# A change to a kernel

A Trainium2 kernel in raw Bass. Each change is traced through the code before it is run; then its result is given, and at the end why.

## The inputs

From the reference program:

~~~python
kernel_name = 'mk_xattn_ffn_d2_seqx_r8_37a8e2'
~~~

The reference program's inputs, by name, type and shape:

~~~text
x: float32 [16, 56, 256]
ctx_1024: float32 [16, 1500, 128]
L0_xattn_Wq: float32 [256, 256]
L0_xattn_bq: float32 [256]
L0_xattn_Wk: float32 [128, 256]
L0_xattn_bk: float32 [256]
L0_xattn_Wv: float32 [128, 256]
L0_xattn_bv: float32 [256]
L0_xattn_Wkv_dca: float32 [128, 512]
L0_xattn_bkv_dca: float32 [512]
L0_xattn_qn_w: float32 [16]
L0_xattn_qn_b: float32 [16]
L0_xattn_kn_w: float32 [16]
L0_xattn_kn_b: float32 [16]
L0_xattn_kn_dca_w: float32 [16]
L0_xattn_kn_dca_b: float32 [16]
L0_xattn_Wo: float32 [256, 256]
L0_xattn_bo: float32 [256]
L0_ffn_input_ids: int32 [4, 128]
L0_ffn_gate_w: float32 [16, 256]
L0_ffn_gate_b: float32 [16]
L0_ffn_W1: float32 [16, 176, 256]
L0_ffn_W3: float32 [16, 176, 256]
L0_ffn_W2: float32 [16, 256, 176]
L0_ffn_Ws1: float32 [176, 256]
L0_ffn_Ws3: float32 [176, 256]
L0_ffn_Ws2: float32 [256, 176]
L1_xattn_Wq: float32 [256, 2048]
L1_xattn_Wk: float32 [128, 2048]
L1_xattn_Wv: float32 [128, 2048]
L1_xattn_Wo: float32 [2048, 256]
L1_xattn_gq: float32 [128]
L1_xattn_gk: float32 [128]
L1_ffn_w_gate: float32 [832, 256]
L1_ffn_w_up: float32 [832, 256]
L1_ffn_w_down: float32 [256, 832]
~~~

## The kernel

This version passes the check below. Parts that the changes do not touch are left out, as marked.

~~~python
from contextlib import ExitStack
import numpy as np
import concourse.bass as bass
# ... lines 4 to 9 stand in the diff
ACT = mybir.ActivationFunctionType
X = mybir.AxisListType.X
P = 128
B, NQ, D = 16, 56, 256
C, H = 128, 16
HQ = H * NQ
HALF = HQ // 2
SEQ, DCA = 1500, 16
NK = 12
TT = 2 * NQ
NT = B // 2
T = B * NQ
HD0, HD1 = D // H, 128
E, CAP, FF = 16, 128, 176
FI = 832
FT = 7
LASTF = FI - 6 * P
KR1 = SEQ - (NK - 1) * P
KR0 = KR1 - DCA
RING = 4
MAGIC = 12582912.0
class Shared:
    pass
# ... lines 33 to 49 stand in the diff
        kd = wd[:, :].rearrange("p (h d) -> p h d", h=H)
        bkd = g.bkdrow[0:1, :].rearrange("p (h d) -> p h d", h=H)
# ... lines 52 to 58 stand in the diff
            sp.dma_start(wall[:, 2048:2304], g.a["L0_Wk"]).then_inc(w_in, 16)
# ... lines 60 to 90 stand in the diff
                    pe.matmul(slot[2][0:DCA, 512:768], g.ones[0:1, 0:DCA], g.bkdrow[0:1, :],
                              start=False, stop=True).then_inc(dca_prod, 1)
        @block.scalar
        def _(act):
# ... lines 95 to 116 stand in the diff
            heads_of = [(km, k0, P), (bkm, bk0, 1), (kmd, kd, P), (bkmd, bkd, 1)]
            for mean, w, _ in heads_of:
                dve.tensor_reduce(mean[:, :], w, X, ALU.add).then_inc(cent, 1)
            dve.memset(g.rk[:, :, :, :], 1.0).then_inc(cent, 1)
            dve.wait_ge(cent, 5)
# ... lines 122 to 154 stand in the diff
        st, mv, rs = sb("st", [TT, NT, 6]), sb("mv", [TT, NT, 2]), sb("rs", [TT, NT])
        ps = [ctx.enter_context(nc.psum_tensor(f"{name}_ps{i}", [P, 512], F32)) for i in range(4)]
        stats, std, xn_ready = g.sem(f"{name}_stats"), g.sem(f"{name}_std"), g.sem(f"{name}_xn_ready")
        tr, copied = g.sem(f"{name}_tr"), g.sem(f"{name}_copied")
        block = ctx.enter_context(nc.Block())
        @block.vector
        def _(dve):
            for t in range(NT):
                dve.bn_stats(st[:, t, :], g.x[:, t, :]).then_inc(stats, 1)
            dve.wait_ge(stats, NT)
            for t in range(NT):
                dve.bn_aggr(mv[:, t, :], st[:, t, :]).then_inc(stats, 1)
            dve.wait_ge(stats, 2 * NT)
            dve.tensor_scalar(rs[:, :], mv[:, :, 1], 1e-5, None, ALU.add).then_inc(std, 1)
            dve.wait_ge(std, 2)
            dve.reciprocal(rs[:, :], rs[:, :]).then_inc(std, 1)
            dve.wait_ge(std, 3)
            for t in range(NT):
                dve.tensor_scalar(g.xn[:, t, :], g.x[:, t, :], mv[:, t, 0:1], rs[:, t:t + 1],
                                  ALU.subtract, ALU.mult).then_inc(xn_ready, 1)
            for n in range(0, 4, 2):
                dve.wait_ge(tr, n + 1)
                dve.tensor_copy(g.xnT[:, n // 2, 0:HALF], ps[n][:, 0:HALF]).then_inc(copied, 1)
        @block.scalar
        def _(act):
            act.wait_ge(std, 1)
            act.activation(rs[:, :], rs[:, :], ACT.Sqrt).then_inc(std, 1)
            for n in range(1, 4, 2):
                act.wait_ge(tr, n + 1)
                act.activation(g.xnT[:, n // 2, HALF:T], ps[n][:, 0:HALF], ACT.Copy).then_inc(copied, 1)
        @block.tensor
        def _(pe):
            for n in range(4):
                k, half = n // 2, n % 2
                pe.wait_ge(xn_ready, 4 * half + 4)
                for t in range(4):
                    mm = pe.transpose(ps[n][:, t * TT:(t + 1) * TT],
                                      g.xn[:, 4 * half + t, k * P:(k + 1) * P], g.ident[0:TT, 0:TT])
                mm.then_inc(tr, 1)
def phase_queries(nc, g, layer):
    with ExitStack() as ctx:
        sb = lambda n, s, d=F32: ctx.enter_context(nc.sbuf_tensor(f"q{layer}_{n}", s, d))
        groups = H if layer else 2
        wq = [sb(f"wq{i}", [P, 2, P]) for i in range(2)]
        qT, sq, rq = sb("qT", [P, T]), sb("sq", [P, T]), sb("rq", [P, T])
        qn = [sb(f"qn{i}", [P, T]) for i in range(2)]
        ps = [ctx.enter_context(nc.psum_tensor(f"q{layer}_ps{i}", [P, 2, 512], F32)) for i in range(4)]
        S = lambda n: g.sem(f"q{layer}_{n}")
        if layer:
            wk = [sb(f"wk{i}", [P, C]) for i in range(2)]
            wks = [sb(f"wks{i}", [P, C]) for i in range(2)]
            scale = sb("scale", [P, 3])
            qout = [sb(f"qout{i}", [P, T]) for i in range(2)]
            w_in = [S("w_in0"), S("w_in1")]
# ... lines 209 to 216 left out
            def _(sp):
                with nc.allow_non_contiguous_dma(reason="columns of 128 scales"):
                    sp.dma_start(scale[:, 0:1], g.a["gq"]).then_inc(sc_in, 16)
                    sp.dma_start(scale[:, 1:2], g.a["gk"]).then_inc(sc_in, 16)
                def load(h, i):
                    sp.dma_start(wq[i][:, :, :], g.a["L1_Wq"][h]).then_inc(w_in[i], 16)
                    sp.dma_start(wk[i][:, :], g.a["L1_WkT"][h]).then_inc(w_in[i], 16)
                for i in range(2):
                    load(i, i)
                def store(h, i):
                    sp.wait_ge(out_copied, h + 1)
                    sp.dma_start(g.qdram[1][:, :, bass.ds(h * NQ, NQ)].rearrange("b c q -> c b q"),
                                 qout[i][:, :].rearrange("c (b q) -> c b q", b=B)).then_inc(out_free[i], 16)
                with sp.Fori(0, H // 2 - 1) as u:
                    for i in range(2):
                        store(2 * u + i, i)
                        load(2 * u + i + 2, i)
                for i in range(2):
                    store(H - 2 + i, i)
                for i in range(2):
                    sp.wait_ge(out_free[i], 16 * (H // 2))
            @block.tensor
            def _(pe):
                with pe.Fori(0, H // 2) as u:
                    for i in range(2):
                        h = 2 * u + i
                        pe.wait_ge(w_in[i], 32 * u + 32)
                        pe.wait_ge(qc_ready, h)
                        for half in range(2):
                            for k in range(2):
                                mm = pe.matmul(pq[:, half, 0:HALF], wq[i][:, k, :],
                                               g.xnT[:, k, half * HALF:(half + 1) * HALF],
                                               start=(k == 0), stop=(k == 1))
                        mm.then_inc(q_ready, 1)
                        pe.wait_ge(sq_ready, h + 1)
                        for half in range(2):
                            mm = pe.matmul(psum[:, half, 0:HALF], g.ones[:, :],
                                           sq[:, half * HALF:(half + 1) * HALF], start=True, stop=True)
                        mm.then_inc(sum_ready, 1)
                        pe.wait_ge(qn_ready, h + 1)
                        pe.wait_ge(wk_ready, h + 1)
                        pe.wait_ge(out_copied, h)
                        for half in range(2):
                            mm = pe.matmul(pout[i][:, half, 0:HALF], wks[i][:, :],
                                           qn[i][:, half * HALF:(half + 1) * HALF], start=True, stop=True)
                        mm.then_inc(out_ready, 1)
            @block.scalar
            def _(act):
                with act.Fori(0, H // 2) as u:
                    for i in range(2):
                        h = 2 * u + i
                        act.wait_ge(qc_ready, h + 1)
                        act.wait_ge(sum_ready, h)
                        act.activation(sq[:, :], qT[:, :], ACT.Square).then_inc(sq_ready, 1)
                        act.wait_ge(rq_steps, 3 * h + 1)
                        act.activation(rq[:, :], rq[:, :], ACT.Sqrt).then_inc(rq_steps, 1)
            @block.vector
            def _(dve):
                dve.wait_ge(sc_in, 32)
                dve.tensor_scalar(scale[:, 2:3], scale[:, 0:1], scale[:, 1:2], HD1 ** -0.5,
                                  ALU.mult, ALU.mult).then_inc(sc_ready, 1)
                dve.wait_ge(sc_ready, 1)
                with dve.Fori(0, H // 2) as u:
                    for i in range(2):
                        h = 2 * u + i
                        dve.wait_ge(w_in[i], 32 * u + 32)
# ... lines 283 to 287 left out
                        dve.tensor_scalar(v2(rq), psum[:, :, 0:HALF], 1.0 / HD1, 1e-5, ALU.mult, ALU.add)\
                           .then_inc(rq_steps, 1)
                        dve.wait_ge(rq_steps, 3 * h + 2)
                        dve.reciprocal(rq[:, :], rq[:, :]).then_inc(rq_steps, 1)
# ... lines 292 to 300 left out
        wqa = sb("wqa", [P, 2, D])
        cols = sb("cols", [P, 2, 5])
# ... lines 303 to 313 left out
        block = ctx.enter_context(nc.Block())
# ... lines 315 to 317 left out
        def _(sp):
            sp.dma_start(wk_in[:, :, :, :], g.a["k0T"]).then_inc(in_done, 16)
            sp.dma_start(wqa[:, :, :], g.a["L0_Wq"]).then_inc(in_done, 16)
            sp.dma_start(cols[:, :, :], g.a["cols0"]).then_inc(in_done, 16)
            def store(v, h, m2, i, u):
                sp.wait_ge(copied, m2 + 1)
                sp.dma_start(g.qdram[2 * v][:, :, bass.ds(h * NQ, NQ)].rearrange("b c q -> c b q"),
                             qout[i][:, :].rearrange("c (b q) -> c b q", b=B)).then_inc(stored[i], 16)
            for r in range(4):
                v, half = r // 2, r % 2
                with sp.Fori(0, 4) as u:
                    for i in range(2):
                        store(v, half * 8 + 2 * u + i, r * 8 + 2 * u + i, i, u)
            for n in range(3):
                sp.dma_start(g.bdram[:, n, :].rearrange("b (h q) -> h b q", h=H),
                             parts[:, n, :].rearrange("h (b q) -> h b q", b=B)).then_inc(b_stored, 16)
            sp.dma_start(g.bdram_d.rearrange("b (h q) -> h b q", h=H),
                         bt[:, 1, :].rearrange("h (b q) -> h b q", b=B)).then_inc(b_stored, 16)
            sp.wait_ge(b_stored, 64)
            for i in range(2):
                sp.wait_ge(stored[i], 16 * NL // 2)
        @block.tensor
        def _(pe):
# ... lines 341 to 369 left out
            for r in range(4):
                with pe.Fori(0, 4) as u:
# ... lines 372 to 380 left out
        def _(act):
            for half in range(2):
                act.wait_ge(dve_done, 3 + 6 * half)
                act.activation(sq[:, :], qc[:, :], ACT.Square).then_inc(act_done, 1)
                act.wait_ge(dve_done, 4 + 6 * half)
                act.activation(rq[:, :], rq[:, :], ACT.Sqrt).then_inc(act_done, 1)
        @block.vector
        def _(dve):
# ... lines 389 to 394 left out
            for half in range(2):
                d0 = 6 * half
                dve.wait_ge(pe_done, 2 + 3 * half)
                dve.tensor_scalar(v2(qa), ps[0][:, :, 0:HALF], cols[:, half, 0:1], None, ALU.add)\
# ... lines 399 to 402 left out
                dve.tensor_scalar(v2(rq), ps[2][:, :, 0:HALF], 1.0 / HD0, 1e-6, ALU.mult, ALU.add)\
                   .then_inc(dve_done, 1)
                dve.wait_ge(act_done, 2 + 2 * half)
                dve.reciprocal(rq[:, :], rq[:, :]).then_inc(dve_done, 1)
# ... lines 407 to 409 left out
                dve.tensor_scalar(qs[half][:, :], qc[:, :], cols[:, half, 1:2], cols[:, half, 2:3],
                                  ALU.mult, ALU.add).then_inc(dve_done, 1)
            for v in range(2):
                for half in range(2):
                    ins = dve.tensor_scalar(mkw[:, v, half, :], g.hmask[:, :], cols[:, half, 3 + v:4 + v],
                                            HD0 ** -0.5, ALU.mult, ALU.mult)
# ... lines 416 to 428 left out
            for n in range(3):
                dve.tensor_copy(parts[:, n, :], bt[:, 0, :]).then_inc(b_ready, 1)
                dve.wait_ge(b_ready, 4 + 2 * n)
                dve.tensor_tensor(bt[:, 0, :], bt[:, 0, :], parts[:, n, :], ALU.subtract).then_inc(b_ready, 1)
                dve.wait_ge(b_ready, 5 + 2 * n)
            for r in range(4):
                v, half = r // 2, r % 2
                with dve.Fori(0, 4) as u:
# ... lines 437 to 443 left out
def phase_attention(nc, g, kind):
    nk = 1 if kind == 2 else NK
    rows = lambda j: DCA if kind == 2 else P if j < NK - 1 else (KR1 if kind == 1 else KR0)
    first = SEQ - DCA if kind == 2 else 0
    ncol = DCA if kind == 2 else SEQ
    rp = DCA if kind == 2 else P
    qd, od = g.qdram[kind], g.odram[kind]
    with ExitStack() as ctx:
        sb = lambda n, s, d=F32: ctx.enter_context(nc.sbuf_tensor(f"a{kind}_{n}", s, d))
        two = lambda n, s, d=F32: [sb(f"{n}{i}", s, d) for i in range(2)]
        yT, y1, Q = two("yT", [P, ncol]), two("y1", [rp, nk, C + 1]), two("Q", [P, HQ])
        bias = two("bias", [3, HQ], BF16) if kind == 0 else two("biasd", [1, HQ])
        ones3 = sb("ones3", [3, P], BF16)
        S = two("S", [rp, nk, HQ])
        mx, mb = sb("mx", [P, HQ]), sb("mb", [rp, HQ])
        mcol, diag = sb("mcol", [P, FT]), sb("diag", [P, FT, P])
        rden, on, oT = sb("rden", [P, FT]), sb("on", [P, FT, C]), sb("oT", [P, HQ])
# ... lines 461 to 463 left out
        N = lambda n: g.sem(f"a{kind}_{n}")
        yT_in, y_in, one_set = [N("yT_in0"), N("yT_in1")], [N("y_in0"), N("y_in1")], N("one_set")
# ... lines 466 to 470 left out
        block = ctx.enter_context(nc.Block())
# ... lines 472 to 476 left out
        def steps(eng, step):
            step(0, 0, 0, True, False, False)
            step(1, 0, 1, True, True, False)
            with eng.Fori(0, (B - 2) // 2) as u:
                for i in range(2):
                    step(2 * u + 2 + i, u + 1, i, True, True, True)
            step(B, B // 2, 0, False, True, True)
            step(B + 1, B // 2, 1, False, False, True)
        @block.sync
        def _(sp):
            def load(b, i):
                sp.dma_start(yT[i][:, :], g.a["ctxT"][b, :, first:SEQ]).then_inc(yT_in[i], 16)
                sp.dma_start(Q[i][:, :], qd[b]).then_inc(yT_in[i], 16)
                if kind == 0:
                    sp.dma_start(bias[i][:, :], g.bdram[b]).then_inc(yT_in[i], 16)
                if kind == 2:
                    sp.dma_start(bias[i][:, :], g.bdram_d[bass.ds(b, 1), :]).then_inc(yT_in[i], 16)
            def load_y(b, i):
                n = rows(nk - 1)
                if kind != 2:
                    sp.dma_start(y1[i][:, 0:NK - 1, 0:C],
                                 g.a["ctx"][b, 0:(NK - 1) * P, :].rearrange("(j p) c -> p j c", p=P)).then_inc(y_in[i], 16)
                r0 = first + (nk - 1) * P
                sp.dma_start(y1[i][0:n, nk - 1, 0:C], g.a["ctx"][b, r0:r0 + n, :]).then_inc(y_in[i], 16)
# ... lines 501 to 504 left out
            with sp.Fori(0, (B - 2) // 2) as u:
# ... lines 506 to 511 left out
            sp.wait_ge(stored, 16 * B)
# ... lines 513 to 515 left out
        def _(pe):
            def step(b, pair, i, front, back, out):
                def scores(j):
                    n = rows(j)
                    for half in range(2):
# ... lines 521 to 529 left out
                        cols = slice(half * HALF, (half + 1) * HALF)
                        mm = pe.matmul(ring[r][0:n, 0:HALF], yT[i][:, j * P:j * P + n], Q[i][:, cols],
                                       start=True, stop=(kind == 1))
                        if kind != 1:
                            one = ones3[:, 0:n] if kind == 0 else g.ones[0:1, 0:n]
                            mm = pe.matmul(ring[r][0:n, 0:HALF], one, bias[i][:, cols], start=False, stop=True)
# ... lines 536 to 547 left out
                def transposes_out():
                    pe.wait_ge(on_ready, 3 * (b - 1))
                    for k, (lo, hi) in enumerate(TI):
                        if k == 0:
                            pe.wait_ge(mT_taken, 2 * min(b, B) if is_int(b) else 2 * b)
# ... lines 553 to 558 left out
                if front:
                    pe.wait_ge(yT_in[i], (pair + 1) * LW)
# ... lines 561 to 572 left out
                if front:
# ... lines 574 to 586 left out
                    for half in range(2):
                        r = (USES * i + SC + half) % RING
                        mm = pe.matmul(ring[r][0:rp, 0:HALF], g.ones[:, 0:rp],
# ... lines 590 to 594 left out
        def _(dve):
            dve.memset(ones3[:, :], 1.0).then_inc(one_set, 1)
# ... lines 597 to 602 left out
            def step(b, pair, i, front, back, out):
                for j in range(nk):
                    n = rows(j)
                    if front:
                        for half in range(2):
# ... lines 608 to 611 left out
                            if kind == 2:
                                rk = g.rkd[0:n, b, 8 * half:8 * half + 8]
                            else:
                                rk = g.rk[0:n, b, j, hoff + 8 * half:hoff + 8 * half + 8]
                            dve.tensor_tensor(
                                S[i][0:n, j, half * HALF:(half + 1) * HALF].rearrange("p (h q) -> p h q", h=8),
                                ring[r][0:n, 0:HALF].rearrange("p (h q) -> p h q", h=8),
                                rk.unsqueeze(2).broadcast_to([n, 8, NQ]), ALU.mult).then_inc(s_scaled, 1)
# ... lines 620 to 636 left out
                if back:
# ... lines 638 to 640 left out
                    for k, (lo, hi) in enumerate(OI):
                        den = ob[k][:, 0:(hi - lo) * (C + 1)].rearrange("p (a n) -> p a n", n=C + 1)
                        ins = dve.reciprocal(rden[:, lo:hi], den[:, :, C])
# ... lines 644 to 652 left out
        def _(pool):
            def step(b, pair, i, front, back, out):
                if not back:
                    return
                for j in range(nk):
                    n = rows(j)
                    if j == 0:
                        pool.wait_ge(mb_ready, 2 * b)
                    pool.tensor_tensor(S[1 - i][0:n, j, :], S[1 - i][0:n, j, :], mb[0:n, :], ALU.subtract)\
                        .then_inc(shifted, 1)
            steps(pool, step)
        @block.scalar
        def _(act):
            def step(b, pair, i, front, back, out):
                for j in range(nk):
                    n = rows(j)
                    if back:
                        act.wait_ge(shifted, nk * (b - 1) + j + 1)
                        act.activation(S[1 - i][0:n, j, :], S[1 - i][0:n, j, :], ACT.Exp).then_inc(p_ready, 1)
                    if out and j == min(5, nk - 1):
                        if not (is_int(b) and b == 2):
                            act.wait_ge(stored, 16 * (b - 2))
                        for k, (lo, hi) in enumerate(TI):
                            act.wait_ge(oT_ready, 2 * (b - 2) + k + 1)
                            act.activation(oT[:, lo * P:hi * P], tb[:, 0:(hi - lo) * P], ACT.Copy).then_inc(oT_copied, 1)
                        act.wait_ge(oT_copied, 2 * (b - 1))
                        act.dma_start(od[b - 2], oT[:, :]).then_inc(stored, 16)
                if front:
                    if back:
                        act.wait_ge(shifted, nk * b)
                    for half in range(2):
                        r = (USES * i + SC + half) % RING
                        act.wait_ge(mb_psum, 2 * b + half + 1)
                        act.activation(mb[:, half * HALF:(half + 1) * HALF], ring[r][0:rp, 0:HALF], ACT.Copy)\
                           .then_inc(mb_ready, 1)
            steps(act, step)
def phase_project(nc, g, layer):
    with ExitStack() as ctx:
        sb = lambda n, s, d=F32: ctx.enter_context(nc.sbuf_tensor(f"p{layer}_{n}", s, d))
        V = 1 if layer else 2
        src = [g.odram[1]] if layer else [g.odram[0], g.odram[2]]
        M = sb("M", [P, V * H, D])
        wv = sb("wv", [P, V * H, C])
        wo = sb("wo", [P, H if layer else 2, D])
        NB = B // 2
# ... lines 698 to 701 left out
        N = lambda n: g.sem(f"p{layer}_{n}")
        w_in, ot_in, masked = N("w_in"), [N("ot_in0"), N("ot_in1")], N("masked")
        m_ready, m_copied, acc_ready, added = N("m_ready"), N("m_copied"), N("acc_ready"), N("added")
        sum_ready, back = N("sum_ready"), N("back")
        if not layer:
            v0 = sb("v0", [P, 2, 2, C])
            bv, bvs, bo, bias = sb("bv", [P, 2, 2]), sb("bvs", [P, 2]), sb("bo", [1, D]), sb("bias", [P, 2])
            bias_steps = N("bias_steps")
        block = ctx.enter_context(nc.Block())
        NM = V * H // 2
        @block.sync
        def _(sp):
            if layer:
                sp.dma_start(wv[:, :, :], g.a["L1_WvT"].rearrange("h d c -> d h c")).then_inc(w_in, 16)
                sp.dma_start(wo[:, :, :], g.a["L1_Wo"].rearrange("h d n -> d h n")).then_inc(w_in, 16)
            else:
                sp.dma_start(v0[:, :, :, :], g.a["v0T"]).then_inc(w_in, 16)
                sp.dma_start(wo[:, :, :], g.a["L0_Wo"]).then_inc(w_in, 16)
                sp.dma_start(bv[:, :, :], g.a["bv0"]).then_inc(w_in, 16)
                sp.dma_start(bo[:, :], g.a["bo0"]).then_inc(w_in, 16)
            for n in range(NCH):
                if n >= 2:
                    sp.wait_ge(acc_ready, n - 1)
                half = n % 2
                sp.dma_start(ot[half][:, :, :], src[n // 2][half * NB:(half + 1) * NB].rearrange("b c n -> c b n"))\
                    .then_inc(ot_in[half], 16)
        @block.tensor
        def _(pe):
            pe.wait_ge(w_in, 32 if layer else 64)
            if not layer:
                pe.wait_ge(masked, 1)
                pe.wait_ge(bias_steps, 1)
                for dk in range(2):
                    cols = slice(dk * P, (dk + 1) * P)
                    for half in range(2):
                        pe.matmul(ps[7][:, dk:dk + 1], wo[:, half, cols], bvs[:, half:half + 1],
                                  start=(half == 0), stop=False)
                    mm = pe.matmul(ps[7][:, dk:dk + 1], bo[0:1, cols], g.ones[0:1, 0:1], start=False, stop=True)
                mm.then_inc(bias_steps, 1)
            for m in range(NM):
                if m >= 4:
                    pe.wait_ge(m_copied, m - 3)
                for k in range(2):
                    h = 2 * m + k
                    rhs = wo[:, h, :] if layer else wo[:, (h % H) // 8, :]
                    mm = pe.matmul(ps[m % 4][:, k * D:(k + 1) * D], wv[:, h, :], rhs, start=True, stop=True)
# ... lines 748 to 772 left out
        def _(act):
            for m in range(1, NM, 2):
                act.wait_ge(m_ready, m + 1)
                act.wait_ge(m_copied, m)
                act.activation(M[:, 2 * m:2 * m + 2, :].rearrange("p a n -> p (a n)"), ps[m % 4][:, :], ACT.Copy)\
                    .then_inc(m_copied, 1)
        @block.vector
        def _(dve):
            if not layer:
                dve.wait_ge(w_in, 64)
# ... lines 783 to 787 left out
                dve.tensor_tensor(bvs[:, :], bv[:, 0, :], bv[:, 1, :], ALU.add).then_inc(bias_steps, 1)
# ... lines 789 to 798 left out
            for half in range(2):
                dve.wait_ge(acc_ready, NCH - 1 + half)
                for dk in range(2):
                    dst = sumT[:, dk, half * HALF:(half + 1) * HALF]
                    if layer:
                        dve.tensor_copy(dst, ps[4 + 2 * half + dk][:, 0:HALF]).then_inc(sum_ready, 1)
                    else:
                        dve.tensor_scalar(dst, ps[4 + 2 * half + dk][:, 0:HALF], bias[:, dk:dk + 1], None, ALU.add)\
                           .then_inc(sum_ready, 1)
            for m in range(NT // 2):
                dve.wait_ge(back, m + 1)
                xs = g.x[:, 2 * m:2 * m + 2, :]
                dve.tensor_tensor(xs, xs, ps[m][0:TT, :].rearrange("p (a n) -> p a n", a=2), ALU.add).then_inc(added, 1)
def phase_moe(nc, g):
    SLOTS = E * CAP
    NOE = 99.0
    with ExitStack() as ctx:
        sb = lambda n, s, d=F32: ctx.enter_context(nc.sbuf_tensor(f"m_{n}", s, d))
        N = lambda n: g.sem(f"m_{n}")
        r3 = lambda n: sb(n, [TT, NT, E])
        gw, gb, eid, trash, low = sb("gw", [P, 2, E]), sb("gb", [TT, E]), sb("eid", [TT, E]), \
            sb("trash", [TT, 2, NT]), sb("low", [TT, TT])
# ... lines 821 to 827 left out
        w2 = [sb(f"w2{i}", [P, 2, D]) for i in range(2)]
# ... lines 829 to 831 left out
        yg = sb("yg", [TT, 2 * NT, D])
        ps = [ctx.enter_context(nc.psum_tensor(f"m_ps{i}", [P, 512], F32)) for i in range(8)]
        c_in, w_in, x_in = N("c_in"), [N("w_in0"), N("w_in1")], [N("x_in0"), N("x_in1")]
# ... lines 835 to 842 left out
        block = ctx.enter_context(nc.Block())
        xbuf, ybuf = g.xbuf, g.ybuf
        @block.sync
        def _(sp):
            consts = [(gw, g.a["gw"]), (gb, g.a["gb"]), (eid, g.a["eid"]), (trash, g.a["trash"]), (low, g.a["low"])]
            for dst, src in consts:
                sp.dma_start(dst[tuple(slice(None) for _ in dst.shape)], src).then_inc(c_in, 16)
            def load_w(e, i):
                sp.dma_start(w13[i][:, :, 0, 0:FF], g.a["W1T"][e]).then_inc(w_in[i], 16)
                sp.dma_start(w13[i][:, :, 1, 0:FF], g.a["W3T"][e]).then_inc(w_in[i], 16)
                sp.dma_start(w2[i][:, 0, :], g.a["W2T"][e, 0:P, :]).then_inc(w_in[i], 16)
                sp.dma_start(w2[i][0:FF - P, 1, :], g.a["W2T"][e, P:FF, :]).then_inc(w_in[i], 16)
# ... lines 855 to 868 left out
            with sp.Fori(0, E // 2 - 1) as u:
# ... lines 870 to 877 left out
        def _(pool):
            pool.memset(zero[:, :], 0.0).then_inc(zeroed, 1)
            for i in range(2):
                pool.memset(w13[i][:, :, :, :], 0.0).then_inc(w_zero, 1)
            pool.wait_ge(zero_out, 16 * (SLOTS // 1024))
            pool.wait_ge(steps, 29)
            for t in range(NT):
                for k in range(2):
                    pool.indirect_dma_start(
                        out=xbuf, out_offset=bass.IndirectOffsetOnAxis(ap=su[:, k * NT + t:k * NT + t + 1], axis=0),
                        in_=g.xn[:, t, :], in_offset=None).then_inc(scattered, 16)
            for i in range(2):
                pool.wait_ge(y_stored[i], 16 * (E // 2))
            for t in range(NT):
                for k in range(2):
                    n = k * NT + t
                    pool.indirect_dma_start(
                        out=yg[:, n, :], out_offset=None, in_=ybuf,
                        in_offset=bass.IndirectOffsetOnAxis(ap=gu[:, n:n + 1], axis=0)).then_inc(gathered, 16)
            pool.wait_ge(gathered, 16 * 2 * NT)
        @block.tensor
        def _(pe):
# ... lines 900 to 905 left out
            pe.wait_ge(w_in[0], 64)
# ... lines 907 to 916 left out
            flat = A[:, :, :].rearrange("p t e -> p (t e)")
            pe.matmul(ps[0][0:TT, 0:E], low[:, :], flat[:, 0:E], start=True, stop=True, skip_group_check=True)
            pe.matmul(ps[0][0:TT, E:NT * E], low[:, :], flat[:, E:NT * E], start=True, stop=False,
                      skip_group_check=True)
            for t in reversed(range(NT - 1)):
                mm = pe.matmul(ps[0][0:TT, (t + 1) * E:NT * E].rearrange("p (t e) -> p t e", e=E), g.ones[0:TT, 0:TT],
# ... lines 923 to 928 left out
            for t in range(NT):
                if t >= 2:
                    pe.wait_ge(sh_added, t - 1)
                pe.matmul(ps[5 + t % 2][0:TT, 0:D], hs[:, 0, t * TT:(t + 1) * TT], w2[0][:, 0, :], start=True, stop=False)
                pe.matmul(ps[5 + t % 2][0:TT, 0:D], hs[0:FF - P, 1, t * TT:(t + 1) * TT], w2[0][0:FF - P, 1, :],
                          start=False, stop=True).then_inc(sh_out, 1)
            pe.wait_ge(sh_added, NT)
            with pe.Fori(0, E // 2) as u:
                for k in range(2):
                    e, i = 2 * u + k, 1 - k
                    pe.wait_ge(x_in[i], 16 * u + 16)
                    pe.wait_ge(w_in[i], 64 * u + (128 if k else 64))
# ... lines 941 to 956 left out
                for k in range(2):
# ... lines 958 to 960 left out
                    pe.matmul(ps[4 * k + 3][:, 0:D], he[i][:, 0:P], w2[i][:, 0, :], start=True, stop=False)
                    pe.matmul(ps[4 * k + 3][:, 0:D], he[i][0:FF - P, P:2 * P], w2[i][0:FF - P, 1, :],
                              start=False, stop=True).then_inc(y_psum, 1)
        @block.scalar
        def _(act):
            act.wait_ge(steps, 2)
            act.activation(ex[:, :, :], ab[:, :, :], ACT.Exp, scale=-1.0).then_inc(act_steps, 1)
            for part in range(2):
# ... lines 969 to 974 left out
                if part == 0:
# ... lines 976 to 978 left out
                    act.activation(sc[:, :, :], sc[:, :, :], ACT.Sqrt).then_inc(act_steps, 1)
            with act.Fori(0, E // 2) as u:
# ... lines 981 to 985 left out
                for k in range(2):
# ... lines 987 to 989 left out
                    act.activation(ye[i][:, :], ps[4 * k + 3][:, 0:D], ACT.Copy).then_inc(y_ready, 1)
        @block.vector
        def _(dve):
# ... lines 993 to 1008 left out
            step(dve.tensor_scalar(a3(up), a3(ex), 1.0, None, ALU.add))
            step(dve.tensor_scalar(a3(dd), a3(up), 1.0, 1e-30, ALU.subtract, ALU.max))
            dve.reciprocal(a3(sk), a3(dd)).then_inc(side, 1)
# ... lines 1012 to 1015 left out
            step(dve.tensor_tensor(a3(sk), a3(sk), a3(tmp), ALU.add))
            step(dve.tensor_tensor(a3(sk), a3(sk), a3(ex), ALU.mult))
            step(dve.scalar_tensor_tensor(out=a3(sc), in0=a3(lg), scalar=0.0, in1=a3(sk), op0=ALU.max,
                                          op1=ALU.add))
            dve.wait_ge(act_steps, 3)
            step(dve.tensor_tensor(a3(sk), a3(sc), be(gb[:, :]), ALU.add))
            for k in range(2):
# ... lines 1023 to 1026 left out
                if k == 0:
                    step(dve.tensor_tensor(a3(oh[0]), be(eid[:, :]), bt(ei[:, 0, :]), ALU.is_equal))
                    dve.scalar_tensor_tensor(out=a3(sk), in0=a3(oh[0]), scalar=-3e38, in1=a3(sk), op0=ALU.mult,
                                             op1=ALU.add).then_inc(side, 1)
# ... lines 1031 to 1035 left out
            for k in range(2):
                dve.tensor_tensor(a3(tmp if k else up), a3(oh[k]), a3(sc), ALU.mult).then_inc(side, 1)
                dve.wait_ge(side, 5 + 2 * k)
                dve.tensor_reduce(w[:, k, :], a3(tmp if k else up), X, ALU.add).then_inc(side, 1)
# ... lines 1040 to 1044 left out
            for k in range(2):
                dve.tensor_tensor(a3(tmp if k else up), a3(oh[k]), a3(pos), ALU.mult).then_inc(side, 1)
                dve.wait_ge(side, 9 + 2 * k)
                dve.tensor_reduce(ps_[:, k, :], a3(tmp if k else up), X, ALU.add).then_inc(side, 1)
# ... lines 1049 to 1053 left out
            dve.tensor_tensor(a3(gidx), a3(gidx), a3(base), ALU.add).then_inc(side, 1)
            dve.tensor_tensor(a3(sidx), a3(sidx), a3(trash), ALU.subtract).then_inc(side, 1)
# ... lines 1056 to 1064 left out
            for part in range(2):
                for half in range(2):
# ... lines 1067 to 1069 left out
                    dve.tensor_scalar(e_, e_, 1.0, None, ALU.add).then_inc(side, 1)
                    dve.wait_ge(side, 18 + 2 * n)
                    dve.reciprocal(e_, e_).then_inc(side, 1)
# ... lines 1073 to 1077 left out
            for t in range(NT):
                dve.wait_ge(sh_out, t + 1)
                dve.tensor_tensor(g.x[:, t, :], g.x[:, t, :], ps[5 + t % 2][0:TT, 0:D], ALU.add).then_inc(sh_added, 1)
            with dve.Fori(0, E // 2) as u:
# ... lines 1082 to 1085 left out
                for k in range(2):
                    e, i = 2 * u + k, 1 - k
                    dve.wait_ge(e_exp, e + 1)
                    dve.tensor_scalar(ee[i][:, :], ee[i][:, :], 1.0, None, ALU.add).then_inc(e_steps, 1)
                    dve.wait_ge(e_steps, 3 * e + 1)
                    dve.reciprocal(ee[i][:, :], ee[i][:, :]).then_inc(e_steps, 1)
# ... lines 1092 to 1096 left out
            for t in range(NT):
                for k in range(2):
# ... lines 1099 to 1102 left out
                    dve.scalar_tensor_tensor(out=g.x[:, t, :], in0=yg[:, n, :], scalar=w[:, k, t:t + 1],
                                             in1=g.x[:, t, :], op0=ALU.mult, op1=ALU.add).then_inc(summed, 1)
def phase_bitlinear(nc, g):
    with ExitStack() as ctx:
        sb = lambda n, s, d=F32: ctx.enter_context(nc.sbuf_tensor(f"b_{n}", s, d))
        N = lambda n: g.sem(f"b_{n}")
# ... lines 1109 to 1120 left out
        w_in, wd_zero, sums, w_steps, wsum_psum = N("w_in"), N("wd_zero"), N("sums"), N("w_steps"), N("wsum_psum")
# ... lines 1122 to 1124 left out
        block = ctx.enter_context(nc.Block())
# ... lines 1126 to 1129 left out
        def _(sp):
            sp.dma_start(wf[0][:, :, :], g.a["WgT"]).then_inc(w_in, 16)
            sp.dma_start(wf[1][:, :, :], g.a["WuT"]).then_inc(w_in, 16)
            sp.wait_ge(wd_zero, 1)
            sp.dma_start(wf[2][:, 0:FT - 1, :], g.a["WdT"][0:(FT - 1) * P, :].rearrange("(f p) d -> p f d", p=P))\
              .then_inc(w_in, 16)
            sp.dma_start(wf[2][0:LASTF, FT - 1, :], g.a["WdT"][(FT - 1) * P:FI, :]).then_inc(w_in, 16)
            o = g.out.rearrange("b q d -> (b q) d").rearrange("(t p) d -> p t d", p=TT)
            for half in range(2):
                sp.wait_ge(added, 4 * half + 4)
                sp.dma_start(o[:, 4 * half:4 * half + 4, :], g.x[:, 4 * half:4 * half + 4, :]).then_inc(stored, 16)
            sp.wait_ge(stored, 32)
        @block.gpsimd
        def _(pool):
            pool.memset(wf[2][:, FT - 1, :], 0.0).then_inc(wd_zero, 1)
        @block.tensor
        def _(pe):
            pe.wait_ge(sums, 3)
            pe.matmul(pw[:, 0:3], g.ones[:, :], wabs[:, :], start=True, stop=True).then_inc(wsum_psum, 1)
# ... lines 1149 to 1189 left out
        def _(act):
            with act.Fori(0, NT) as t:
                act.wait_ge(gu_psum, t + 1)
                act.wait_ge(x_steps, 15)
                act.activation(th[:, :], pgu[0][0:TT, 0:FI], ACT.Tanh, scale=sg[:, bass.ds(t, 1)]).then_inc(tanh_ready, 1)
        @block.vector
        def _(dve):
            count = float(FI * D)
            for m in range(3):
                dve.wait_ge(w_in, 64)
                dve.tensor_reduce(wabs[:, m:m + 1], wf[m][:, :, :], mybir.AxisListType.XY, ALU.add,
                                  apply_absolute_value=True).then_inc(sums, 1)
# ... lines 1202 to 1205 left out
            dve.reciprocal(sx[:, :], ma[:, :]).then_inc(x_steps, 1)
# ... lines 1207 to 1213 left out
            dve.tensor_scalar(xq[:, :, :], xq[:, :, :], -128.0, MAGIC, ALU.max, ALU.add).then_inc(sums, 1)
            dve.wait_ge(sums, 4)
            dve.tensor_scalar(xq[:, :, :], xq[:, :, :], MAGIC, None, ALU.subtract).then_inc(x_steps, 1)
# ... lines 1217 to 1219 left out
            dve.reciprocal(wsc[:, :], wm[:, :]).then_inc(w_steps, 1)
            dve.wait_ge(w_steps, 2)
            for m in range(3):
# ... lines 1223 to 1225 left out
                dve.tensor_scalar(w, w, -1.0, MAGIC, ALU.max, ALU.add).then_inc(w_steps, 1)
                dve.wait_ge(w_steps, 3 * m + 4)
                dve.tensor_scalar(wq[m][:, :, :], w, MAGIC, None, ALU.subtract).then_inc(w_steps, 1)
# ... lines 1229 to 1241 left out
            with dve.Fori(0, NT) as t:
# ... lines 1243 to 1245 left out
                dve.scalar_tensor_tensor(out=hh[:, :], in0=th[:, :], scalar=1.0, in1=pgu[0][0:TT, 0:FI],
                                         op0=ALU.add, op1=ALU.mult).then_inc(h_steps, 1)
# ... lines 1248 to 1254 left out
                dve.reciprocal(hm[:, 2:3], hm[:, 1:2]).then_inc(h_steps, 1)
# ... lines 1256 to 1260 left out
                dve.tensor_scalar(hh[:, :], hh[:, :], -128.0, MAGIC, ALU.max, ALU.add).then_inc(h_sc, 1)
                dve.wait_ge(h_sc, 3 * t + 3)
                dve.tensor_scalar(hh[:, :], hh[:, :], MAGIC, None, ALU.subtract).then_inc(h_steps, 1)
# ... lines 1264 to 1271 left out
                dve.scalar_tensor_tensor(out=g.x[:, t, :], in0=pd[0:TT, 0:D], scalar=hm[:, 2:3], in1=g.x[:, t, :],
                                         op0=ALU.mult, op1=ALU.add).then_inc(added, 1)
def phase_setup(nc, g):
    loaded = g.sem("loaded")
    n = 0
    with nc.Block() as block:
        @block.sync
        def _(sp):
            items = [(g.x, g.a["x"]), (g.ident, g.a["ident"]), (g.ones, g.a["ones"]), (g.cen, g.a["cen"]), (g.blk, g.a["blk"]),
                     (g.hmask, g.a["hmask"]), (g.bk0row, g.a["bk0"]), (g.bkdrow, g.a["bkd"])]
            for dst, src in items:
                sp.dma_start(dst[tuple(slice(None) for _ in dst.shape)], src).then_inc(loaded, 16)
            sp.wait_ge(loaded, 16 * len(items))
def build(nc, a, out):
    with ExitStack() as ctx:
        sb = lambda n, s, d=F32: ctx.enter_context(nc.sbuf_tensor(n, s, d))
        g = Shared()
        g.a, g.out = a, out
        g.sem = nc.alloc_semaphore
        g.x, g.xn = sb("x", [TT, NT, D]), sb("xn", [TT, NT, D])
        g.xnT = sb("xnT", [P, 2, T])
        g.rk = sb("rk", [P, B, NK, 2 * H])
        g.rkd = sb("rkd", [DCA, B, H])
        g.ident, g.ones = sb("ident", [P, P]), sb("ones", [P, P])
        g.cen, g.blk, g.hmask = sb("cen", [P, P]), sb("blk", [P, P]), sb("hmask", [P, 8])
        g.bk0row, g.bkdrow = sb("bk0row", [1, D]), sb("bkdrow", [1, D])
# ... lines 1298 to 1315 left out
def laid_out(i):
# ... lines 1317 to 1327 left out
    cols = np.stack([np.stack([bq[s], rep(i["L0_xattn_qn_w"]), rep(i["L0_xattn_qn_b"]),
# ... lines 1329 to 1377 left out
~~~

## The check

Each version is built for the chip and then run in the instruction-level simulator with its race detector on. The run must end, and the outputs must be finite and agree with the reference within bounds. A version can fail by a data race, a semaphore race, a deadlock, NaN or inf, wrong values, a read of memory that it has not written, or a refusal by the build. The simulator fills memory that was never written with NaN and refuses most reads of bytes that still belong to an earlier tile.

## Change 1, to the kernel above

~~~diff
--- before.py
+++ after.py
@@ -4,6 +4,7 @@
 from concourse import mybir
 F32 = mybir.dt.float32
 BF16 = mybir.dt.bfloat16
+F32R = mybir.dt.float32r
 U32 = mybir.dt.uint32
 I32 = mybir.dt.int32
 ALU = mybir.AluOpType
@@ -33,17 +34,22 @@
 def phase_norms(nc, g):
     with ExitStack() as ctx:
         sb = lambda n, s, d=F32: ctx.enter_context(nc.sbuf_tensor(n, s, d))
-        wall = sb("n_wall", [P, 2304])
+        WN = (H * HD1 + D)
+        wall = sb("n_wall", [P, WN])
+        wh, wl = sb("n_wh", [P, WN], F32R), sb("n_wl", [P, WN], F32R)
         yT = [sb(f"n_yT{i}", [P, SEQ]) for i in range(2)]
+        yh, yl = [[sb(f"n_{n}{i}", [P, SEQ], F32R) for i in range(2)] for n in ("yh", "yl")]
         sq = sb("n_sq", [P, 3, 1024])
         km = sb("n_km", [P, H])
         bkm = sb("n_bkm", [1, H])
+        bpart, bparts, ones3 = sb("n_bpart", [1, 3, D], BF16), sb("n_bparts", [3, D], BF16), sb("n_ones3", [3, P], BF16)
         slot = [ctx.enter_context(nc.psum_tensor(f"n_slot{i}", [P, 1024], F32)) for i in range(3)]
         W = [1024, 1024, 256]
         w_in, yT_in = g.sem("n_w_in"), [g.sem("n_yT_in0"), g.sem("n_yT_in1")]
-        w_ready, cent = g.sem("n_w_ready"), g.sem("n_cent")
+        w_ready, cent, w_split = g.sem("n_w_ready"), g.sem("n_cent"), g.sem("n_w_split")
+        b_steps, b_in, y_high, y_split = g.sem("n_b_steps"), g.sem("n_b_in"), g.sem("n_y_high"), g.sem("n_y_split")
         prod, slot_free = g.sem("n_prod"), g.sem("n_slot_free")
-        sq_free, sums = g.sem("n_sq_free"), g.sem("n_sums")
+        sq_free, scaled, rooted, inverted = g.sem("n_sq_free"), g.sem("n_scaled"), g.sem("n_rooted"), g.sem("n_inverted")
         wd, sqd = sb("n_wd", [P, D]), sb("n_sqd", [DCA, D])
         kmd, bkmd = sb("n_kmd", [P, H]), sb("n_bkmd", [1, H])
         dca_prod, dca_taken, dca_sums = g.sem("n_dca_prod"), g.sem("n_dca_taken"), g.sem("n_dca_sums")
@@ -52,7 +58,6 @@
         block = ctx.enter_context(nc.Block())
         k0 = wall[:, 2048:2304].rearrange("p (h d) -> p h d", h=H)
         bk0 = g.bk0row[0:1, :].rearrange("p (h d) -> p h d", h=H)
-        TILES = B * NK
         @block.sync
         def _(sp):
             sp.dma_start(wall[:, 0:2048], g.a["L1_Wk"]).then_inc(w_in, 16)
@@ -60,31 +65,49 @@
             sp.dma_start(wd[:, :], g.a["L0_Wkd"]).then_inc(w_in, 16)
             for i in range(2):
                 sp.dma_start(yT[i][:, :], g.a["ctxT"][i]).then_inc(yT_in[i], 16)
+            sp.wait_ge(b_steps, 5)
+            for n in range(3):
+                sp.dma_start(bparts[n:n + 1, :], bpart[0:1, n, :]).then_inc(b_in, 16)
             with sp.Fori(0, B // 2 - 1) as u:
                 for i in range(2):
                     sp.wait_ge(dca_prod, 2 * u + i + 1)
                     sp.dma_start(yT[i][:, :], g.a["ctxT"][2 * u + 2 + i]).then_inc(yT_in[i], 16)
+            sp.wait_ge(b_in, 48)
+        @block.gpsimd
+        def _(pool):
+            pool.memset(ones3[:, :], 1.0).then_inc(b_steps, 1)
+            pool.wait_ge(w_in, 48)
+            pool.tensor_copy(wh[:, 0:2048], wall[:, 0:2048]).then_inc(w_split, 1)
+            with pool.Fori(0, B // 2) as u:
+                for i in range(2):
+                    pool.wait_ge(yT_in[i], 16 * u + 16)
+                    pool.wait_ge(y_split, 2 * u + i)
+                    pool.wait_ge(dca_prod, (2 * u + i) - i)
+                    pool.tensor_copy(yh[i][:, :], yT[i][:, :]).then_inc(y_high, 1)
+                    pool.wait_ge(y_high, 2 * u + i + 1)
+                    pool.tensor_tensor(yl[i][:, :], yT[i][:, :], yh[i][:, :], ALU.subtract).then_inc(y_split, 1)
         @block.tensor
         def _(pe):
-            pe.wait_ge(w_in, 48)
-            pe.wait_ge(w_ready, 4)
+            pe.wait_ge(w_split, 4)
+            pe.wait_ge(b_in, 48)
             with pe.Fori(0, B // 2) as u:
                 for i in range(2):
-                    pe.wait_ge(yT_in[i], 16 * u + 16)
+                    pe.wait_ge(y_split, 2 * u + i + 1)
                     for j in range(NK):
                         n = P if j < NK - 1 else KR1
                         tile = (2 * u + i) * NK + j
-                        lhs = yT[i][:, j * P:j * P + n]
+                        high, low = yh[i][:, j * P:j * P + n], yl[i][:, j * P:j * P + n]
                         for s in range(3):
                             pe.wait_ge(slot_free, tile * 3 + s + 1)
                             for c in range(0, W[s], 512):
                                 w = min(512, W[s] - c)
-                                mm = pe.matmul(slot[s][0:n, c:c + w], lhs,
-                                               wall[:, 1024 * s + c:1024 * s + c + w],
-                                               start=True, stop=(s < 2))
+                                cols = slice(1024 * s + c, 1024 * s + c + w)
+                                dst = slot[s][0:n, c:c + w]
+                                pe.matmul(dst, high, wh[:, cols], start=True, stop=False)
+                                pe.matmul(dst, high, wl[:, cols], start=False, stop=False)
+                                mm = pe.matmul(dst, low, wh[:, cols], start=False, stop=(s < 2))
                             if s == 2:
-                                mm = pe.matmul(slot[s][0:n, 0:256], g.ones[0:1, 0:n], g.bk0row[0:1, :],
-                                               start=False, stop=True)
+                                mm = pe.matmul(slot[s][0:n, 0:256], ones3[:, 0:n], bparts[:, :], start=False, stop=True)
                             mm.then_inc(prod, 1)
                     pe.wait_ge(dca_taken, 2 * u + i)
                     pe.matmul(slot[2][0:DCA, 512:768], yT[i][:, SEQ - DCA:SEQ], wd[:, :], start=True, stop=False)
@@ -95,22 +118,21 @@
             act.sem_inc(slot_free, 3)
             with act.Fori(0, B // 2) as u:
                 for i in range(2):
+                    b = 2 * u + i
                     for j in range(NK):
                         n = P if j < NK - 1 else KR1
-                        tile = (2 * u + i) * NK + j
+                        tile = b * NK + j
                         for s in range(3):
                             act.wait_ge(prod, tile * 3 + s + 1)
                             act.wait_ge(sq_free, tile * 3 + s + 1)
                             act.activation(sq[0:n, s, 0:W[s]], slot[s][0:n, 0:W[s]], ACT.Square)\
                                .then_inc(slot_free, 1)
-                    act.wait_ge(dca_prod, 2 * u + i + 1)
-                    act.wait_ge(dca_sums, 2 * u + i)
+                    act.wait_ge(dca_prod, b + 1)
+                    act.wait_ge(dca_sums, b)
                     act.activation(sqd[:, :], slot[2][0:DCA, 512:768], ACT.Square).then_inc(dca_taken, 1)
-            act.wait_ge(sums, 3)
-            act.activation(g.rkd[:, :, :].rearrange("p b h -> p (b h)"),
-                           g.rkd[:, :, :].rearrange("p b h -> p (b h)"), ACT.Sqrt).then_inc(sums, 1)
-            act.activation(g.rk[:, :, :, :].rearrange("p b j h -> p (b j h)"),
-                           g.rk[:, :, :, :].rearrange("p b j h -> p (b j h)"), ACT.Sqrt).then_inc(sums, 1)
+                    act.wait_ge(scaled, 3 * b + 3)
+                    act.activation(g.rk[:, b, :, :], g.rk[:, b, :, :], ACT.Sqrt).then_inc(rooted, 1)
+                    act.activation(g.rkd[:, b, :], g.rkd[:, b, :], ACT.Sqrt).then_inc(rooted, 1)
         @block.vector
         def _(dve):
             dve.wait_ge(w_in, 48)
@@ -122,33 +144,44 @@
             for mean, w, n in heads_of:
                 dve.scalar_tensor_tensor(out=w, in0=mean[:, :, None].broadcast_to([n, H, HD0]),
                                          scalar=-1.0 / HD0, in1=w, op0=ALU.mult, op1=ALU.add).then_inc(w_ready, 1)
+            dve.wait_ge(w_ready, 4)
+            dve.wait_ge(w_split, 1)
+            dve.tensor_tensor(wl[:, 0:2048], wall[:, 0:2048], wh[:, 0:2048], ALU.subtract).then_inc(w_split, 1)
+            dve.tensor_copy(wh[:, 2048:2304], wall[:, 2048:2304]).then_inc(w_split, 1)
+            for n in range(3):
+                dve.tensor_copy(bpart[:, n, :], g.bk0row[:, :]).then_inc(b_steps, 1)
+                dve.wait_ge(b_steps, 2 + 2 * n) if n else dve.wait_ge(b_steps, 2)
+                if n < 2:
+                    dve.tensor_tensor(g.bk0row[:, :], g.bk0row[:, :], bpart[:, n, :], ALU.subtract).then_inc(b_steps, 1)
+                    dve.wait_ge(b_steps, 3 + 2 * n)
+            dve.wait_ge(w_split, 3)
+            dve.tensor_tensor(wl[:, 2048:2304], wall[:, 2048:2304], wh[:, 2048:2304], ALU.subtract).then_inc(w_split, 1)
             dve.sem_inc(sq_free, 3)
             with dve.Fori(0, B // 2) as u:
                 for i in range(2):
+                    b = 2 * u + i
                     for j in range(NK):
                         n = P if j < NK - 1 else KR1
-                        tile = (2 * u + i) * NK + j
+                        tile = b * NK + j
                         for s in range(3):
                             dve.wait_ge(slot_free, tile * 3 + s + 1 + 3)
                             heads = 8 if s < 2 else H
                             dve.tensor_reduce(
-                                g.rk[0:n, 2 * u + i, j, 8 * s:8 * s + heads],
+                                g.rk[0:n, b, j, 8 * s:8 * s + heads],
                                 sq[0:n, s, 0:W[s]].rearrange("p (h d) -> p h d", h=heads),
                                 X, ALU.add).then_inc(sq_free, 1)
-                    dve.wait_ge(dca_taken, 2 * u + i + 1)
-                    dve.tensor_reduce(g.rkd[:, 2 * u + i, :], sqd[:, :].rearrange("p (h d) -> p h d", h=H),
+                    dve.wait_ge(dca_taken, b + 1)
+                    dve.tensor_reduce(g.rkd[:, b, :], sqd[:, :].rearrange("p (h d) -> p h d", h=H),
                                       X, ALU.add).then_inc(dca_sums, 1)
-            dve.wait_ge(sq_free, TILES * 3 + 3)
-            dve.wait_ge(dca_sums, B)
-            r1, r0 = g.rk[:, :, :, 0:H], g.rk[:, :, :, H:2 * H]
-            dve.tensor_scalar(r1, r1, 1.0 / HD1, 1e-5, ALU.mult, ALU.add).then_inc(sums, 1)
-            dve.tensor_scalar(r0, r0, 1.0 / HD0, 1e-6, ALU.mult, ALU.add).then_inc(sums, 1)
-            dve.tensor_scalar(g.rkd[:, :, :], g.rkd[:, :, :], 1.0 / HD0, 1e-6, ALU.mult, ALU.add).then_inc(sums, 1)
-            dve.wait_ge(sums, 5)
-            flatd = g.rkd[:, :, :].rearrange("p b h -> p (b h)")
-            dve.reciprocal(flatd, flatd).then_inc(sums, 1)
-            flat = g.rk[:, :, :, :].rearrange("p b j h -> p (b j h)")
-            dve.reciprocal(flat, flat).then_inc(sums, 1)
+                    dve.wait_ge(sq_free, (b + 1) * NK * 3 + 3)
+                    r1, r0, rd = g.rk[:, b, :, 0:H], g.rk[:, b, :, H:2 * H], g.rkd[:, b, :]
+                    dve.tensor_scalar(r1, r1, 1.0 / HD1, 1e-5, ALU.mult, ALU.add).then_inc(scaled, 1)
+                    dve.tensor_scalar(r0, r0, 1.0 / HD0, 1e-6, ALU.mult, ALU.add).then_inc(scaled, 1)
+                    dve.wait_ge(dca_sums, b + 1)
+                    dve.tensor_scalar(rd, rd, 1.0 / HD0, 1e-6, ALU.mult, ALU.add).then_inc(scaled, 1)
+                    dve.wait_ge(rooted, 2 * b + 2)
+                    dve.reciprocal(g.rk[:, b, :, :], g.rk[:, b, :, :]).then_inc(inverted, 1)
+                    dve.reciprocal(rd, rd).then_inc(inverted, 1)
 def phase_layernorm(nc, g, name):
     with ExitStack() as ctx:
         sb = lambda n, s, d=F32: ctx.enter_context(nc.sbuf_tensor(f"{name}_{n}", s, d))
~~~

### Trace

1. The hunks in order.
- Hunk 1 adds the dtype name `F32R`.
- Hunk 2 sizes `wall` by `WN`. It adds `wh`, `wl`, `yh`, `yl`, `bpart`, `bparts` and `ones3`, adds semaphores `w_split`, `b_steps`, `b_in`, `y_high`, `y_split`, and replaces `sums` by `scaled`, `rooted`, `inverted`.
- Hunk 3 removes `TILES`.
- Hunk 4 adds SP copies `bpart` to `bparts`, a new Pool program, and three split matmuls per PSUM chunk on PE.
- Hunk 5 moves the Sqrt on ACT into the batch loop.
- Hunk 6 adds the weight and bias splits on DVE and moves scale and reciprocal into the batch loop.

2. Sizes. `WN` = 16*128 + 256 = 2304, so the literal slices 0:2048 and 2048:2304 fit. New bytes per partition: `wh` and `wl` 18432, `yh` and `yl` 24000, `bpart` 1536, `bparts` 512, `ones3` 256, about 44.7 KB in all. With `wall` 9216, `yT` 12000, `sq` 12288, `rk` 24576 and the resident `x`, `xn`, `xnT` of about 23.5 KB, the visible sum is near 127 KB. The Trainium skill on SBUF gives about 208 KiB usable, so space raises no question.

3. Weight split. Can `wh` or `wl` be read early, or taken from uncentred weights?
- Pool waits `w_in` 48 and copies `wall[:, 0:2048]` to `wh`, so `w_split` is 1. Centring writes only `k0`, which is `wall[:, 2048:2304]`, plus `bk0`, `kd` and `bkd`, so there is no overlap.
- DVE waits `w_ready` 4, so centring has finished, then `w_split` 1. Only Pool can supply that 1, because DVE's own increments come later in its stream.
- DVE writes `wl[:, 0:2048]` and `wh[:, 2048:2304]`; the count becomes 3 in either order, and `wait_ge(w_split, 3)` needs both.
- The last subtract makes 4, and PE waits 4. Every column of both tensors is written and ordered.

4. Bias split. `b_steps` is counted by hand, since Pool and DVE both increment it.
- Pool: `memset(ones3)` adds 1.
- DVE n=0: `tensor_copy(bpart[:, 0, :])` adds 1 and the wait for 2 needs both. The subtract makes 3, and the wait is for 3.
- DVE n=1: the copy makes 4, wait 4 (2+2*1). The subtract makes 5, wait 5 (3+2*1).
- DVE n=2: the copy into `bpart[:, 2, :]` makes 6, wait 6 (2+2*2). There is no subtract.
The chain is therefore strictly ordered and its full count is 6.

5. What does SP require? `sp.wait_ge(b_steps, 5)` stands before all three DMAs `bparts[n:n + 1, :]` from `bpart[0:1, n, :]`. The value 5 comes from the subtract of n=1. At that moment DVE has passed its own wait for 5 and is only about to issue the copy that fills row 2, whose increment is the sixth.
- Rows 0 and 1: their writes are increments 2 and 4, so both are finished at 5.
- Row 2: its write carries increment 6. Could some other count of five include it? It cannot, since DVE reaches that copy only after waiting for 5. So 5 is always met before that copy starts.

6. Does another wait close row 2? Before this point SP has the loads into `wall`, `wd` and `yT`; none waits on DVE in the printed lines. The loop `sp.Fori` with `dca_prod` comes after the three DMAs. The DMA of row 2 is issued third, behind two others, but issue order on SP says nothing about DVE's copy. The Trainium skill on DMA says that a semaphore wait happens on the issuing sequencer before dispatch and that the DMA engines do not wait themselves. Nothing orders the DVE write of `bpart[:, 2, :]` with the DMA read of the same bytes. This is a data race on every schedule. By timing, a copy of 256 elements on one partition would likely land before the third DMA reads, so the bytes may be right in one run; the missing edge remains.

7. Consumer side. PE waits `b_in` 48, three DMAs of 16, the full sum, so no part count is used. `ones3` is covered too: DVE's wait for 2 needs the Pool memset, and that precedes `b_in`. The final `sp.wait_ge(b_in, 48)` adds no cycle.

8. Context split on Pool. Batch b = 2u+i waits `yT_in[i]` at 16u+16, `y_split` at b and `dca_prod` at 2u.
- u=0: the waits on `dca_prod` are 0, and `yh[0]`, `yh[1]` are fresh.
- u=1, i=0: 2 is asked, so batches 0 and 1 have left PE, and `yh[0]` was last read by batch 0. For i=1, `yh[1]` was last read by batch 1, covered by the same 2.
- u=7, i=1, b=15: `dca_prod` 14 covers batch 13.
- `y_high` b+1 orders the read of `yh` by the Pool subtract, as the Trainium skill on GPSIMD asks where cores may differ.
PE waits `y_split` b+1. SP refills `yT[i]` only after `dca_prod` b+1, behind PE's wait on `y_split`, so Pool's reads of `yT` are done. Operands are all SBUF, so Pool's lack of PSUM access does not matter.

9. PSUM groups. Each chunk runs `start=True`, then two without it; in s=2 the bias matmul closes columns 0:256. The DCA group in columns 512:768 of `slot[2]` lies in the next 2 KiB bank, so its `start=True` clears other bits. The two dtypes in one group only affect inputs, as PSUM accumulates in fp32.

10. Batch tail. DVE finishes its reductions for b, waits `dca_taken` b+1, which ACT increments before it waits `scaled` 3b+3, then waits `sq_free` (b+1)*36+3 (b=0: 39, after sem_inc 3 and 36 reductions). The three scales give 3b+3. ACT's two Sqrts give `rooted` 2b+2, which DVE waits before reciprocal. No cycle appears: PE merely pauses on `slot_free`. Rows of `rk` never reduced hold the memset 1.0, so they stay finite. `sums` is no longer waited on in the printed lines.

11. Weighing. The one fault found is the wait for 5 where the write of bias part 2 is the sixth increment. It holds on every schedule, and the race detector should name `bpart` between the DVE copy and SP's third DMA. A read of unwritten bytes is the other face of the same fault, possible only if the DMA is quick. The forecast is a data race.

Verdict before the run: it fails with a data race (chance of passing: 4 in 100).

### Result

The version failed with a data race.

~~~text
RaceCondition: Single-core race (core 0)
READ(n_bpart) without proper synchronization with prior op WRITE(n_bpart) which is DVE instruction #16, but this READ is only synchronized with DVE instructions through #15. The current op is SDMA packets on HWDGE queue of SP (qSPDynamicHW) engines 0,1,2,3,4,5,6,7,8,9,10,11,12,13,14,15 (#15 on engine 0).
Prior Instruction I-1409 : DVE TensorCopy wait:S[n_b_steps]>=5 out=[dt.bfloat16@n_bpart_set+512:[[768, 1], [1, 256]]] in=[dt.float32@bk0row_set:[[256, 1], [1, 256]]]  update:S[n_b_steps]++1
Current Instruction I-84 :  SP DMACopy out=[dt.bfloat16@n_bparts_set+512:[[256, 1], [16, 16], [1, 16]]] in=[dt.bfloat16@n_bpart_set+512:[[768, 1], [16, 16], [1, 16]]] queue=qSPDynamicHW mode=Copy oob_is_err=True cce_op=AluOpType.bypass single_packet=False ant_dge_precooked=False  update:S[n_b_in]+=16
~~~

## Trying a fix

Steps 5 and 6 found this fault. The message's DVE instruction #16 is the `tensor_copy` into row 2 of `bpart`, at byte offset 512, which waits for `n_b_steps` 5 and makes it 6; I-84 is SP's third copy. SP's wait has to count 6.

~~~diff
--- before.py
+++ after.py
@@ -66,5 +66,5 @@
             for i in range(2):
                 sp.dma_start(yT[i][:, :], g.a["ctxT"][i]).then_inc(yT_in[i], 16)
-            sp.wait_ge(b_steps, 5)
+            sp.wait_ge(b_steps, 6)
             for n in range(3):
                 sp.dma_start(bparts[n:n + 1, :], bpart[0:1, n, :]).then_inc(b_in, 16)
~~~

The full count of `b_steps` is 6: one memset, three copies and two subtracts, so a wait for 6 covers every write of `bpart`. DVE's chain needs nothing from the three copies on SP, so no cycle appears. Space does not change. What remains is a second fault that the early stop hid, in the split matmuls, the per-batch `rk` tail or the numeric bounds; none shows in the printed lines. Chance of passing: 88 in 100.

The patched version passed the check.

The run confirms that waiting for the sixth increment removes the race; the patched version was not run on a chip. The cause says "at byte offset 512", but 512 counts bf16 elements; row 2 starts at byte 1024. The patch cures the fault. Rows 0 and 1 now also wait for row 2's copy; a wait for 6 before only the third copy would keep that overlap.

## Why change 1 failed

A consumer must be ordered after every write that it reads: its wait has to count that write's increment, or another chain of waits or drains has to lead from that write to the consumer. SP's wait for 5 left out the sixth increment and no other chain led to the third DMA, as the code's counts and the race message show. Before the change no such hand-over existed: PE read `g.bk0row` directly in its bias matmul, behind `pe.wait_ge(w_ready, 4)`, which included the centring of that row.

A chip has the same missing order and could load stale bytes for the third bias part; not run.

The trace in hindsight. The forecast was right, and step 5 decided it. Steps 4 and 6 recount correctly: DVE's waits are 2, 3, 4, 5, 6, and no other printed SP wait covers the third DMA.

Step 6's remark that the copy "would likely land" in time is a guess about timing; the result shows only the missing order. The passing run of the patched version shows no fault in the Pool split or the batch tail in the simulator, though it did not test those hunks alone.

To carry over. When a change adds a chain counted by one semaphore and a DMA that reads its results, list the increments one by one and check that the DMA's wait includes the increment of the last write it reads, or that another chain of waits or drains orders that write before the DMA. Look hardest where the last loop trip skips an instruction.
